# A change to a kernel

A Trainium2 kernel in raw Bass. Each change is traced through the code before it is run; then its result is given, and at the end why.

## The inputs

From the reference program:

~~~python
kernel_name = 'mk_vit_tower_d1_tok_img768_r4_f0a727'
~~~

The reference program's inputs, by name, type and shape:

~~~text
x: float32 [64, 3, 224, 224]
L0_tok_W_lin: float32 [192, 768]
L0_tok_b_lin: float32 [192]
L0_tok_cls_token: float32 [1, 192]
L0_attn_qkv_weight: float32 [576, 192]
L0_attn_proj_weight: float32 [192, 192]
L0_ffn_gate_weight: float32 [8, 192]
L0_ffn_gate_bias: float32 [8]
L0_ffn_w1: float32 [8, 128, 192]
L0_ffn_w2: float32 [8, 192, 128]
L0_ffn_w3: float32 [8, 128, 192]
L0_ffn_sw1: float32 [128, 192]
L0_ffn_sw2: float32 [192, 128]
L0_ffn_sw3: float32 [128, 192]
~~~

## The kernel

This version passes the check below. Parts that the changes do not touch are left out, as marked.

~~~python
from contextlib import ExitStack
import concourse.bass as bass
from concourse import mybir
F32 = mybir.dt.float32
F16 = mybir.dt.float16
ACT = mybir.ActivationFunctionType
ALU = mybir.AluOpType
AX = mybir.AxisListType
IMAGES = 64
CHANNELS, SIDE, GRID = 3, 224, 14
PS = SIDE // GRID
PATCHES = GRID * GRID
TOKENS = PATCHES + 1
PCHUNKS = CHANNELS * PS * PS // 128
TR = 99
SLOTS = 2 * TR
KEYS = (TR - 1, TR)
C = 192
KC = C // 2
HEADS, D = 12, 16
PAIRS = HEADS // 2
QUAD = 4
QUADS = HEADS // QUAD
HS = 64
CHUNKS = HEADS // 2
KSHIFT = D
VB = 32
EXPERTS, INTER = 8, 128
NE = EXPERTS + 1
EGROUPS = 4
TOTAL = IMAGES * TOKENS
LANES = 4
GT = 128 * LANES
FULL = TOTAL // GT
REST = (TOTAL - FULL * GT) // LANES
SX = 64.0
SW = 256.0
SS = SX * SW
SV = 16.0
SQ = 16.0
SA = 64.0
EPS = 1e-5
UNROLL = 8
HB = 8
def reached(value):
    return not isinstance(value, int) or value > 0
def settle(eng, settled):
    eng.sem_inc(settled, 1)
class Index:
    def __init__(self, i, c, unroll=UNROLL, limit=IMAGES):
        self.i, self.c, self.unroll, self.limit = i, c, unroll, limit
    def back(self, d):
        return Index(self.i, self.c - d, self.unroll, self.limit)
    @property
    def known(self):
        return isinstance(self.i, int)
    def active(self):
        return not self.known or 0 <= self.unroll * self.i + self.c < self.limit
    def times(self, per, plus=0):
        return self.i * (self.unroll * per) + (self.c * per + plus)
    def halves(self, per, plus=0):
        return self.i * (self.unroll // 2 * per) + (self.c // 2 * per + plus)
    def quarters(self, per, plus=0):
        return self.i * (self.unroll // 4 * per) + (self.c // 4 * per + plus)
    def mod(self, m):
        return self.c % m
def vit_layer(nc, xp, w_lin, bias_cls, w_qkv, w_proj, w_gate, gate_bias, w13, w2,
              ident, before4, before8, out):
    hidden_dram = nc.dram_tensor("hidden_dram", [IMAGES, TOKENS, C], F32).ap()
    with ExitStack() as ctx:
        def sb(name, shape, dt=F32):
            return ctx.enter_context(nc.sbuf_tensor(name, shape, dt))
        def sem(name):
            return ctx.enter_context(nc.semaphore(name))
        with ExitStack() as passing:
            def sa(name, shape, dt=F32):
                return passing.enter_context(nc.sbuf_tensor(name, shape, dt))
# ... lines 78 to 84 left out
            gate_hi, gate_lo = split_pair("gate", [128, 2, EXPERTS])
            w13_hi, w13_lo = split_pair("w13", [128, 2, NE, 2, INTER])
            w2_hi, w2_lo = split_pair("w2", [INTER, NE, C])
            id32 = sb("id32", [128, 128])
            biascls = sb("biascls", [TR, 2, C])
            gbias = sb("gbias", [128, LANES, EXPERTS])
            bef4 = sb("bef4", [128, EGROUPS, EGROUPS])
            bef8 = sb("bef8", [128, EXPERTS, EXPERTS])
# ... lines 93 to 98 stand in the diff
            gate_f = stage("gate_f", [128, 2, EXPERTS])
            w13_f = stage("w13_f", [128, 2, NE, 2, INTER])
            w2_f = stage("w2_f", [INTER, NE, C])
            qk_mean = stage("qk_mean", [128, 2, 2 * HEADS])
            weights = [(lin_f, w_lin), (qkv_f, w_qkv), (proj_f, w_proj), (w13_f, w13), (w2_f, w2), (gate_f, w_gate)]
            consts_a = [(id32, ident), (biascls, bias_cls)]
            consts_b = [(gbias, gate_bias), (bef4, before4), (bef8, before8)]
# ... lines 106 to 125 left out
            v = [sa(f"v{p}", [TR, 2, HEADS, VB]) for p in range(2)]
            prob = [sa(f"prob{q}", [TR, QUAD, 2, SLOTS]) for q in range(QUADS)]
            oT = [sa(f"oT{p}", [128, QUADS, SLOTS]) for p in range(2)]
            o_rden = sa("o_rden", [TR, 2, HEADS])
            o_norm = sa("o_norm", [TR, 2, 256])
# ... lines 131 to 139 stand in the diff
            "weights consts_a consts_b lin_f qkv_f proj_f w13_f w2_f gate_f qk_mean minus_half "
            "w13_hi w13_lo w2_hi w2_lo gate_hi gate_lo").split())
    (lin_hi, lin_lo, x_hi, x_lo, qkv_hi, qkv_lo, proj_hi, proj_lo, id32, biascls, eps, eps_qk, xin,
     h, stats, meanvar, h_rstd, h_lnvar, xnorm, xT_hi, xT_lo, qk_sq, qk_var, qk_lnvar, qk_rstd,
     qk_norm, qk_strips, id16, qT, kT, v, prob, oT, o_rden, o_norm, onT_hi, onT_lo, h2) = (
        bufs[n] for n in (
# ... lines 146 to 148 left out
    with ExitStack() as ctx:
        def ps(name, shape, dt=F32):
            return ctx.enter_context(nc.psum_tensor(name, shape, dt))
        ps_hid = ps("ps_hid", [128, 512])
# ... lines 153 to 160 left out
        KFIRST = HEADS * HS + KSHIFT
# ... lines 162 to 171 left out
        w_loaded = [sem(f"w_loaded{n}") for n in range(len(weights))]
        consts_a_loaded, consts_b_loaded = sem("consts_a_loaded"), sem("consts_b_loaded")
        lin_hi_done, qkv_hi_done, proj_hi_done = sem("lin_hi_done"), sem("qkv_hi_done"), sem("proj_hi_done")
        lin_split, qkv_split, proj_split = sem("lin_split"), sem("qkv_split"), sem("proj_split")
        w_centred = sem("w_centred")
        piece_hi_done, piece_copied, pieces_split = sem("piece_hi_done"), sem("piece_copied"), sem("pieces_split")
        v_zeroed, consts_set = sem("v_zeroed"), sem("consts_set")
# ... lines 179 to 181 left out
        x_in = [sem(f"x_in{p}") for p in range(3)]
        xhi_in = [sem(f"xhi_in{p}") for p in range(3)]
        xlo_done = sem("xlo_done")
        h2_out = [sem(f"h2_out{p}") for p in range(2)]
        hid_done, xT_done, qk_done, v_done = sem("hid_done"), sem("xT_done"), sem("qk_done"), sem("v_done")
        qkT_done, sc_done, av_done = sem("qkT_done"), sem("sc_done"), sem("av_done")
        otok_done, onT_done, proj_done = sem("otok_done"), sem("onT_done"), sem("proj_done")
        xThi_done, sq_done, exp_done = sem("xThi_done"), sem("sq_done"), sem("exp_done")
        qkT_out, v_set, oT_out, onThi_done = sem("qkT_out"), sem("v_set"), sem("oT_out"), sem("onThi_done")
        h_done, stats_done, mv_done = sem("h_done"), sem("stats_done"), sem("mv_done")
        xnorm_done, xTlo_done, qkvar_done, qknorm_done = (
            sem("xnorm_done"), sem("xTlo_done"), sem("qkvar_done"), sem("qknorm_done"))
        qkhi_done, qklo_done, id16_set = sem("qkhi_done"), sem("qklo_done"), sem("id16_set")
        rden_done, onorm_done, onTlo_done, h2_done = (
# ... lines 196 to 201 stand in the diff
        block = ctx.enter_context(nc.Block())
        @block.sync
        def _(sp):
            def load(n):
                q = n.mod(3)
                if reached(n.times(2, -4)):
                    sp.wait_ge(xlo_done, n.times(2, -4))
                sp.dma_start(xin[q][:], xp[n.times(1)]).then_inc(x_in[q], 16)
            def store(n):
                p = n.mod(2)
                sp.wait_ge(h2_done, n.times(1, 1))
                image = hidden_dram[n.times(1)]
                sp.dma_start(image[1:TOKENS].rearrange("(t p) c -> p t c", t=2),
                             h2[p][0:TR - 1, :, :]).then_inc(h2_out[p], 16)
                sp.dma_start(image[0:1], h2[p][TR - 1:TR, 1, :]).then_inc(h2_out[p], 16)
            def load_weight(n):
                tile, dram = weights[n]
                sp.dma_start(tile[:], dram).then_inc(w_loaded[n], 16)
            def step(k):
                if k.c == 2:
                    for n in (W_13, W_2, W_GATE):
                        load_weight(n)
                    for tile, dram in consts_b:
                        sp.dma_start(tile[:], dram).then_inc(consts_b_loaded, 16)
                if k.back(5).active():
# ... lines 227 to 232 stand in the diff
            for tile, dram in consts_a:
                sp.dma_start(tile[:], dram).then_inc(consts_a_loaded, 16)
            load(Index(0, 1))
            load_weight(W_PROJ)
            load(Index(0, 2))
            run(step)
            sp.wait_ge(consts_b_loaded, 16 * len(consts_b))
            for p in range(2):
                sp.wait_ge(h2_out[p], 32 * (IMAGES // 2))
        @block.tensor
        def _(pe):
# ... lines 244 to 249 left out
            def embed(n, part):
                hi, lo = x_hi[n.mod(3)], x_lo[n.mod(2)]
                if part == 0:
# ... lines 253 to 257 left out
                    if reached(n.times(1, -1)):
                        pe.wait_ge(v_set, n.times(1, -1))
                for j in range(4 * part, 4 * part + 4):
# ... lines 261 to 264 left out
                    last = pe.matmul(hid[:, t, :], lo[:, k, s], lin_hi[:, k, :], start=False,
# ... lines 266 to 268 left out
            def transpose_tokens(feat, src, done):
                for t in range(2):
                    for k in range(2):
                        last = pe.transpose(feat[:, k, t * TR:(t + 1) * TR], src[:, t, k * 128:(k + 1) * 128],
# ... lines 273 to 286 left out
            def values(n, embedded):
                if embedded.active():
                    pe.wait_ge(h_done, embedded.times(1, 1))
                for t in range(2):
                    last = from_xT(hid[:, t, :], t, slice(2 * C, 3 * C))
                last.then_inc(v_done, 1)
            def transpose_qk(n, t, w):
# ... lines 294 to 299 left out
                for b in range(CHUNKS):
                    last = pe.transpose(qkT_ps[:, b, :], flat[t][:, w * KFIRST + b * 128:w * KFIRST + b * 128 + 128],
                                        id16[0:TR, 0:TR])
                last.then_inc(qkT_done, 1)
            def scores(n, quad):
# ... lines 305 to 309 left out
                for m in range(2):
                    for place in range(QUAD):
                        rows = slice(HS * (place % 2), HS * (place % 2) + HS)
# ... lines 313 to 316 left out
            def attend(n, quad):
# ... lines 318 to 323 left out
                for m in range(2):
                    rows = slice(0, KEYS[m])
                    for place in range(QUAD):
                        last = pe.matmul(o_quad[VB * place:VB * place + VB, :], v[p][rows, m, QUAD * quad + place, :],
                                         prob[quad][rows, place, m, :], start=(m == 0), stop=(m == 1))
                last.then_inc(av_done, 1)
            def o_by_token(n, t, before, transposed):
# ... lines 331 to 338 left out
                for q in range(QUADS):
                    last = pe.transpose(ps_mix[0:TR, q * 128:(q + 1) * 128], oT[n.mod(2)][:, q, t * TR:(t + 1) * TR],
                                        id32[:])
                last.then_inc(otok_done, 1)
            def project(n):
# ... lines 344 to 347 left out
                for t in range(2):
                    s = slice(t * TR, (t + 1) * TR)
                    last = products(tok[:, t, :], onT_hi[:, :, s], onT_lo[:, :, s], proj_hi, proj_lo)
                last.then_inc(proj_done, 1)
            def step(k):
# ... lines 353 to 397 left out
                if n3.active():
                    scores(n3, 2)
                if k.active():
                    embed(k, 0)
# ... lines 402 to 407 stand in the diff
            def attention_weights():
                act.wait_ge(w_loaded[W_LIN], 16)
                act.activation(lin_hi[:], lin_f[:], ACT.Copy, scale=SW).then_inc(lin_hi_done, 1)
                act.wait_ge(w_centred, 4)
                act.activation(qkv_hi[:], qkv_f[:], ACT.Copy, scale=SW).then_inc(qkv_hi_done, 1)
                act.wait_ge(w_loaded[W_PROJ], 16)
                act.activation(proj_hi[:], proj_f[:], ACT.Copy, scale=SW).then_inc(proj_hi_done, 1)
            def mixture_piece(i):
# ... lines 416 to 427 left out
                act.activation(hi, f, ACT.Copy, scale=SW).then_inc(piece_hi_done, 1)
            def xT_out(n):
# ... lines 430 to 432 left out
                act.activation(xT_hi[:], x_feat, ACT.Copy, scale=SX).then_inc(xThi_done, 1)
            def square(n, t):
# ... lines 435 to 437 left out
                act.activation(qk_sq[:], qk_ps, ACT.Square, scale=1.0 / SS).then_inc(sq_done, 1)
# ... lines 439 to 443 left out
            def qk_rstds(n, t):
                act.wait_ge(qkvar_done, n.times(2, t + 1))
                act.activation(qk_lnvar[:], qk_var[:], ACT.Ln, bias=eps_qk[0:TR],
                               scale=(SS / SQ) ** 2 / D).then_inc(qkln_done, 1)
# ... lines 448 to 461 left out
            def exponent(n, quad, two):
# ... lines 463 to 467 left out
                act.activation(prob[quad][:, places].rearrange("p h m s -> p h (m s)"),
                               ps_sc[0:TR, places, 0:2 * SLOTS], ACT.Exp,
                               scale=D ** -0.5 / (SQ * SQ)).then_inc(exp_done, 1)
# ... lines 471 to 475 left out
            def step(k):
# ... lines 477 to 502 left out
                    exponent(n3, 1, 0)
                    oT_copy(n3, 0)
                    exponent(n3, 1, 1)
                if n2.active():
# ... lines 507 to 517 stand in the diff
            def remainder(lo, hi, f):
                return dve.scalar_tensor_tensor(out=lo, in0=f, scalar=SW, in1=hi, op0=ALU.mult, op1=ALU.subtract)
            def tailed_split(hi, lo, f, done):
                remainder(lo[:, 0], hi[:, 0], f[:, 0])
# ... lines 522 to 524 left out
            def attention_weights():
                dve.wait_ge(w_loaded[W_QKV], 16)
                for k in range(2):
                    qk = qkv_f[:, k, 0:2 * C].rearrange("p (h d) -> p h d", d=D)
                    dve.tensor_reduce(qk_mean[:, k, :], qk, AX.X, ALU.add).then_inc(w_centred, 1)
                dve.wait_ge(w_centred, 2)
                dve.tensor_scalar(qk_mean[:], qk_mean[:], 1.0 / D, None, ALU.mult).then_inc(w_centred, 1)
                dve.wait_ge(w_centred, 3)
                for k in range(2):
                    qk = qkv_f[:, k, 0:2 * C].rearrange("p (h d) -> p h d", d=D)
                    mean = qk_mean[:, k, :].unsqueeze(2).broadcast_to([128, 2 * HEADS, D])
                    last = dve.tensor_tensor(qk, qk, mean, ALU.subtract)
                last.then_inc(w_centred, 1)
# ... lines 538 to 555 left out
            def split(n, half_no):
                i = n.times(1)
                if half_no == 0:
                    dve.wait_ge(x_in[n.mod(3)], 16 * (i // 3 + 1))
                    dve.wait_ge(xhi_in[n.mod(3)], 16 * (i // 3 + 1))
                    if reached(n.times(1, -1)):
                        dve.wait_ge(hid_done, n.times(1, -1))
                ks = slice(3 * half_no, 3 * half_no + 3)
                dve.tensor_tensor(x_lo[n.mod(2)][:, ks, :], xin[n.mod(3)][:, ks, :], x_hi[n.mod(3)][:, ks, :],
                                  ALU.subtract).then_inc(xlo_done, 1)
# ... lines 566 to 622 left out
            def o_out(n, t):
# ... lines 624 to 628 left out
                for first, heads in ((0, HEADS), (C, HEADS - 8)):
                    last = dve.tensor_tensor(
# ... lines 631 to 645 left out
            def step(k):
# ... lines 647 to 680 left out
                    v_copy(n2)
                if n1.active():
                    norm_hidden(n1, 1)
                if k.back(-1).active():
# ... lines 685 to 690 stand in the diff
            run(step)
            dve.wait_ge(pieces_split, PIECES)
        @block.gpsimd
        def _(pool):
            def load_first(n):
                if reached(n.times(1, -2)):
                    pool.wait_ge(hid_done, n.times(1, -2))
                pool.dma_start(x_hi[n.mod(3)][:], xp[n.times(1)]).then_inc(xhi_in[n.mod(3)], 16)
# ... lines 699 to 708 left out
            for p in range(2):
                last = pool.memset(v[p][:].rearrange("p t h e -> p (t h) e")[:, :, D:D + 1], 1.0)
            last.then_inc(consts_set, 1)
            def strips_of(n, t):
                pool.wait_ge(qknorm_done, n.times(2, t + 1))
                if reached(n.times(4, 2 * t - 2)):
# ... lines 715 to 717 left out
                pool.tensor_tensor(low_once[t], qk_norm[t][:].rearrange("p (b h) d -> p b h d", b=2), high_once[t],
                                  ALU.subtract).then_inc(qklo_done, 1)
            for k in range(3, IMAGES + 3):
                if k < IMAGES:
# ... lines 722 to 736 stand in the diff
        brstd = sb("brstd", [128, T])
        bshift = sb("bshift", [128, T])
        bnorm = sb("bnorm", [128, T, C])
        y_hi = sb("y_hi", [128, T, 256], F16)
# ... lines 741 to 751 stand in the diff
        cmp4 = sb("cmp4", [128, T, G, G])
        eq4 = sb("eq4", [128, T, G, G])
        rank4 = sb("rank4", [128, T, G])
        chosen4 = sb("chosen4", [128, T, G])
        drop4 = sb("drop4", [128, T, G])
        masked = sb("masked", [128, T, E])
        cmp8 = sb("cmp8", [128, T, E, E])
        eq8 = sb("eq8", [128, T, E, E])
        rank8 = sb("rank8", [128, T, E])
        wsel = sb("wsel", [128, T, E])
        den = sb("den", [128, T])
        rden = sb("rden", [128, T])
        comb = [sb(f"comb{p}", [128, T, E]) for p in range(2)]
        ps_h1 = [ps(f"ps_h1{b}", [128, 512]) for b in range(2)]
# ... lines 766 to 851 stand in the diff
                    pe.wait_ge(mul_done, g.times(NE, e - 1))
                banks = (ps_h1[b][:, 0:N], ps_h3[b][:, 0:N])
                y_hi, y_lo = yT_hi[p][:, :, 0:N], yT_lo[p][:, :, 0:N]
                for w, bank in enumerate(banks):
                    pe.matmul(bank, w13_hi[:, 0, e, w, :], y_hi[:, 0], start=True, stop=False)
                    pe.matmul(bank, w13_hi[:, 0, e, w, :], y_lo[:, 0], start=False, stop=False)
                    pe.matmul(bank, w13_lo[:, 0, e, w, :], y_hi[:, 0], start=False, stop=False)
                    pe.matmul(bank, w13_hi[:, 1, e, w, :], y_hi[:, 1], start=False, stop=False)
                for w, bank in enumerate(banks):
                    rows = slice(64 * w, 64 * w + 64)
                    last = pe.matmul(bank, w13_lo[rows, 1, e, w, :], y_lo[rows, 1], start=False, stop=True)
                last.then_inc(inner_done, 1)
            def outer_products(g, e):
                R, b = rows_of(g), e % 3
                pe.wait_ge(inlo_done, g.times(NE, e + 1))
                for half_no in range(2):
                    if reached(g.times(2 * NE, 2 * e + half_no - 1)):
                        pe.wait_ge(acc_done, g.times(2 * NE, 2 * e + half_no - 1))
                    for u in range(2):
                        t = 2 * half_no + u
                        s = slice(t * R, (t + 1) * R)
                        dst = ps_y[half_no][0:R, u * C:(u + 1) * C]
                        pe.matmul(dst, in_hi[b][:, s], w2_hi[:, e, :], start=True, stop=False)
                        pe.matmul(dst, in_hi[b][:, s], w2_lo[:, e, :], start=False, stop=False)
# ... lines 876 to 882 stand in the diff
                    inner_products(g, e)
                    if e > 1:
                        outer_products(g, e - 2)
# ... lines 886 to 919 stand in the diff
                if reached(g.times(NE, e - 1)):
                    act.wait_ge(mul_done, g.times(NE, e - 1))
                act.activation(act1[b][:, 0:N], ps_h1[b][:, 0:N], ACT.Silu, scale=1.0 / SS).then_inc(silu_done, 1)
            def inner_first(g, e):
                N, b = T * rows_of(g), e % 3
                act.wait_ge(mul_done, g.times(NE, e + 1))
# ... lines 926 to 962 stand in the diff
                R, p = rows_of(g), g.mod(2)
                r = slice(0, R)
                n = [ROUTE_PARTS[part_no]]
                def then(ins):
# ... lines 967 to 984 left out
                if part_no == 0:
                    dve.wait_ge(tanh_done, g.times(1, 1))
# ... lines 987 to 1005 left out
                if part_no == 5:
# ... lines 1007 to 1011 left out
                    dve.tensor_tensor(comb[p][r], wsel[r], rden[r].unsqueeze(2).broadcast_to([R, T, E]),
                                      ALU.mult).then_inc(route_done, 1)
                assert n[0] == ROUTE_PARTS[part_no + 1]
            def multiply(g, e):
                N, b = T * rows_of(g), (g.c + e) % 2
                dve.wait_ge(silu_done, g.times(NE, e + 1))
                if reached(g.times(NE, e - 2)):
                    dve.wait_ge(inlo_done, g.times(NE, e - 2))
                dve.scalar_tensor_tensor(out=inner[e % 3][:, 0:N], in0=ps_h3[b][:, 0:N], scalar=SA / SS,
                                         in1=act1[b][:, 0:N], op0=ALU.mult, op1=ALU.mult).then_inc(mul_done, 1)
            def accumulate(g, e):
                R, p = rows_of(g), g.mod(2)
# ... lines 1024 to 1027 left out
                before = hin[g.mod(3)] if e == 0 else acc[p]
                if reached(g.times(2 * NE, 2 * e)):
                    dve.wait_ge(acc_done, g.times(2 * NE, 2 * e))
                for half_no in range(2):
                    dve.wait_ge(y_done, g.times(2 * NE, 2 * e + half_no + 1))
                    if e < EXPERTS:
                        for u in range(2):
                            t = 2 * half_no + u
                            last = dve.scalar_tensor_tensor(
                                out=acc[p][0:R, t, :], in0=ps_y[half_no][0:R, u * C:(u + 1) * C],
                                scalar=comb[p][0:R, t, e:e + 1], in1=before[0:R, t, :],
                                op0=ALU.mult, op1=ALU.add)
                    else:
                        two = acc[p][0:R, 2 * half_no:2 * half_no + 2, :].rearrange("p t c -> p (t c)")
                        last = dve.scalar_tensor_tensor(out=two, in0=ps_y[half_no][0:R, 0:2 * C],
# ... lines 1043 to 1057 stand in the diff
                    multiply(g, e)
                    if e > 1:
# ... lines 1060 to 1069 stand in the diff
                        route(following, 3)
                if not following.active():
                    accumulate(g, NE - 2)
                    accumulate(g, NE - 1)
            run(body)
# ... lines 1075 to 1094 stand in the diff
                if e + 1 < NE or g.back(-1).active():
                    pool.wait_ge(silu_done, g.times(NE, e + 2))
# ... lines 1097 to 1123 stand in the diff
           L0_ffn_sw3):
    import numpy as np
    import concourse.bacc as bacc
    from concourse.bass_utils import run_bass_kernel_spmd
    pixels = np.asarray(x).reshape(IMAGES, CHANNELS, GRID, PS, GRID, PS).transpose(0, 1, 3, 5, 2, 4)
    pixels = pixels.reshape(IMAGES, PCHUNKS, 128, PATCHES).transpose(0, 2, 1, 3)
    xp = np.zeros((IMAGES, 128, PCHUNKS, SLOTS), np.float32)
# ... lines 1131 to 1147 left out
    def before(m):
# ... lines 1149 to 1162 left out
~~~

## The check

Each version is built for the chip and then run in the instruction-level simulator with its race detector on. The run must end, and the outputs must be finite and agree with the reference within bounds. A version can fail by a data race, a semaphore race, a deadlock, NaN or inf, wrong values, a read of memory that it has not written, or a refusal by the build. The simulator fills memory that was never written with NaN and refuses most reads of bytes that still belong to an earlier tile.

## Change 1, to the kernel above

~~~diff
--- before.py
+++ after.py
@@ -93,6 +93,7 @@
             eps = sb("eps", [128, 1])
             minus_half = sb("minus_half", [128, LANES])
             eps_qk = sb("eps_qk", [128, 1])
+            rows = MixtureRows(nc, hidden_dram, out, sem, sb, minus_half, gate_hi, gate_lo)
             lin_f = stage("lin_f", [128, PCHUNKS, C])
             qkv_f = stage("qkv_f", [128, 2, 3 * C])
             proj_f = stage("proj_f", [128, 2, C])
@@ -131,9 +132,9 @@
             onT_hi = sa("onT_hi", [128, 2, SLOTS], F16)
             onT_lo = sa("onT_lo", [128, 2, SLOTS], F16)
             h2 = [sa(f"h2{p}", [TR, 2, C]) for p in range(2)]
-            phase_a(nc, xp, hidden_dram, sem, locals())
-        phase_b(nc, hidden_dram, out, sem, sb, locals())
-def phase_a(nc, xp, hidden_dram, sem, bufs):
+            phase_a(nc, xp, hidden_dram, sem, rows, locals())
+        phase_b(nc, out, sem, sb, rows, locals())
+def phase_a(nc, xp, hidden_dram, sem, rows, bufs):
     (weights, consts_a, consts_b, lin_f, qkv_f, proj_f, w13_f, w2_f, gate_f, qk_mean, minus_half,
      w13_hi, w13_lo, w2_hi, w2_lo, gate_hi, gate_lo) = (
         bufs[n] for n in (
@@ -196,6 +197,9 @@
             sem("rden_done"), sem("onorm_done"), sem("onTlo_done"), sem("h2_done"))
         hln_done, hrstd_done, qkln_done, qkrstd_done = (
             sem("hln_done"), sem("hrstd_done"), sem("qkln_done"), sem("qkrstd_done"))
+        def b_group(g):
+            return Index(0, g, 2, rows.GROUPS_B)
+        ps_gate = ps_hid[:, 2 * C:512]
         def run(step):
             for k in range(IMAGES + 5):
                 step(Index(0, k))
@@ -227,6 +231,13 @@
                     store(k.back(5))
                 if k.back(-3).active():
                     load(k.back(-3))
+                if k.c == IMAGES - 6:
+                    for p in range(2):
+                        sp.wait_ge(h2_out[p], 32 * 4)
+                    for g in range(3):
+                        rows.load(sp, b_group(g))
+                if k.c in (IMAGES + 1, IMAGES + 2):
+                    rows.transposes(sp, b_group(0), k.c - IMAGES - 1)
             load_weight(W_LIN)
             load(Index(0, 0))
             load_weight(W_QKV)
@@ -402,6 +413,8 @@
                 if n4.active():
                     o_by_token(n4, 1, n5, n2)
             run(step)
+            pe.wait_ge(v_set, IMAGES)
+            rows.gate(pe, b_group(0), ps_gate)
         @block.scalar
         def _(act):
             act.preload_act_table_set("natural_log_exp_and_others")
@@ -507,11 +520,16 @@
                     qT_copy(n2, 0)
                 if 0 <= k.c - FIRST_PIECE < PIECES:
                     mixture_piece(k.c - FIRST_PIECE)
+                if k.c in (IMAGES, IMAGES + 1):
+                    rows.normalise(act, b_group(0), k.c - IMAGES)
+                if k.c == IMAGES + 3:
+                    act.preload_act_table_set("silu_and_others")
             attention_weights()
             act.wait_ge(consts_a_loaded, 16 * len(consts_a))
             act.activation(id16[:], id32[:], ACT.Copy).then_inc(id16_set, 1)
             act.wait_ge(consts_set, 1)
             run(step)
+            rows.gate_out(act, b_group(0), ps_gate)
         @block.vector
         def _(dve):
             settled = sem("dve_settled_a")
@@ -685,6 +703,12 @@
                     split(k.back(-1), 0)
                 if k.c == 0:
                     attention_weights()
+                if k.c in (IMAGES - 3, IMAGES - 2):
+                    rows.stats_of(dve, b_group(0), k.c - IMAGES + 3)
+                if k.c in (IMAGES + 2, IMAGES + 3):
+                    if k.c == IMAGES + 2:
+                        dve.wait_ge(rows.bneg_done, 1)
+                    rows.stats_of(dve, b_group(1), k.c - IMAGES - 2)
             dve.wait_ge(lin_hi_done, 1)
             remainder(lin_lo[:], lin_hi[:], lin_f[:]).then_inc(lin_split, 1)
             split(Index(0, 0), 0)
@@ -722,15 +746,16 @@
                     load_first(Index(0, k))
                 strips_of(Index(0, k - 3), 0)
                 strips_of(Index(0, k - 3), 1)
-def phase_b(nc, hidden_dram, out, sem, sb, bufs):
-    w13_hi, w13_lo, w2_hi, w2_lo, gate_hi, gate_lo, gbias, bef4, bef8, minus_half = (
-        bufs[n] for n in "w13_hi w13_lo w2_hi w2_lo gate_hi gate_lo gbias bef4 bef8 minus_half".split())
-    with ExitStack() as ctx:
-        def ps(name, shape, dt=F32):
-            return ctx.enter_context(nc.psum_tensor(name, shape, dt))
+                if k == IMAGES - 1:
+                    rows.rstds(pool, b_group(0))
+                if k in (IMAGES + 1, IMAGES + 2):
+                    rows.rest_of(pool, b_group(0), k - IMAGES - 1)
+            rows.rstds(pool, b_group(1))
+class MixtureRows:
+    def __init__(self, nc, hidden_dram, out, sem, sb, minus_half, gate_hi, gate_lo):
         T, E, G = LANES, EXPERTS, EGROUPS
         hin = [sb(f"hin{p}", [128, T, C]) for p in range(3)]
-        acc = [sb(f"acc{p}", [128, T, C]) for p in range(2)]
+        half = sb("half", [128, T, E])
         bstats = sb("bstats", [128, T, 6])
         bmv = sb("bmv", [128, T, 2])
         bvareps = sb("bvareps", [128, T])
@@ -741,11 +766,143 @@
         y_lo = sb("y_lo", [128, T, 256], F16)
         yT_hi = [sb(f"yT_hi{p}", [128, 2, GT], F16) for p in range(3)]
         yT_lo = [sb(f"yT_lo{p}", [128, 2, GT], F16) for p in range(3)]
+        h_in = [sem(f"h_in{p}") for p in range(3)]
+        yT_in = [sem(f"yT_in{p}") for p in range(3)]
+        inner_done, acc_done = sem("inner_done"), sem("acc_done")
+        yhi_done, bst_done, bmv_done = sem("yhi_done"), sem("bst_done"), sem("bmv_done")
+        bnorm_done, ylo_done = sem("bnorm_done"), sem("ylo_done")
+        bve_done, brstd_done, bshift_done, bneg_done = (
+            sem("bve_done"), sem("brstd_done"), sem("bshift_done"), sem("bneg_done"))
+        gate_done, tanh_done = sem("gate_done"), sem("tanh_done")
+        bstat_settled, brest_settled = sem("bstat_settled"), sem("brest_settled")
+        tokens_in = hidden_dram.rearrange("n t c -> (n t) c")
+        tokens_out = out.rearrange("n t c -> (n t) c")
+        LAST = FULL
+        GROUPS_B = FULL + 1
+        def rows_of(g):
+            return REST if g.known and g.i * 2 + g.c == LAST else 128
+        def full(dram):
+            return dram[0:FULL * GT].rearrange("(g p t) c -> g p t c", p=128, t=T)
+        def part(dram, g):
+            if rows_of(g) == 128:
+                return full(dram)[g.times(1)]
+            return dram[FULL * GT:TOTAL].rearrange("(p t) c -> p t c", t=T)
+        def load(sp, g):
+            p = g.mod(3)
+            if reached(g.times(2 * NE, 2 - 6 * NE)):
+                sp.wait_ge(acc_done, g.times(2 * NE, 2 - 6 * NE))
+            sp.dma_start(hin[p][0:rows_of(g)], part(tokens_in, g)).then_inc(h_in[p], 16)
+        def transposes(sp, g, half_no):
+            R, p = rows_of(g), g.mod(3)
+            sp.wait_ge(ylo_done, g.times(2, half_no + 1))
+            if half_no == 0 and reached(g.times(NE, -2 * NE)):
+                sp.wait_ge(inner_done, g.times(NE, -2 * NE))
+            for t in (2 * half_no, 2 * half_no + 1):
+                s = slice(t * R, (t + 1) * R)
+                sp.dma_start_transpose(yT_hi[p][:, :, s], y_hi[0:R, t, :]).then_inc(yT_in[p], 16)
+                sp.dma_start_transpose(yT_lo[p][:, :, s], y_lo[0:R, t, :]).then_inc(yT_in[p], 16)
+        def normalise(act, g, half_no):
+            R, p = rows_of(g), g.mod(3)
+            ts = slice(2 * half_no, 2 * half_no + 2)
+            act.wait_ge(bneg_done, g.times(1, 1))
+            if reached(g.times(2, half_no - 1)):
+                act.wait_ge(ylo_done, g.times(2, half_no - 1))
+            for t in (2 * half_no, 2 * half_no + 1):
+                last = act.activation(bnorm[0:R, t, :], hin[p][0:R, t, :], ACT.Identity,
+                                      scale=brstd[0:R, t:t + 1], bias=bshift[0:R, t:t + 1])
+            last.then_inc(bnorm_done, 1)
+            act.wait_ge(bnorm_done, g.times(2, half_no + 1))
+            if half_no == 0 and reached(g.times(1)):
+                before = g.back(1)
+                act.wait_ge(yT_in[before.mod(3)], 32 * T * (before.c // 3 + 1))
+            act.activation(y_hi[0:R, ts, 0:C], bnorm[0:R, ts, :], ACT.Copy)
+            act.activation(y_hi[0:R, ts, C:256], bnorm[0:R, ts, 128:C], ACT.Copy).then_inc(yhi_done, 1)
+        def stats_of(dve, g, half_no):
+            R, p = rows_of(g), g.mod(3)
+            if half_no == 0:
+                dve.wait_ge(h_in[p], 16 * (g.c // 3 + 1))
+            ts = (2 * half_no, 2 * half_no + 1)
+            for t in ts:
+                dve.bn_stats(bstats[0:R, t, :], hin[p][0:R, t, :]).then_inc(bst_done, 1)
+            dve.wait_ge(bst_done, g.times(T, 2 * half_no + 2))
+            settle(dve, bstat_settled)
+            for t in ts:
+                dve.bn_aggr(bmv[0:R, t, :], bstats[0:R, t, :]).then_inc(bmv_done, 1)
+        def rstds(pool, g):
+            R = rows_of(g)
+            pool.wait_ge(bmv_done, g.times(T, T))
+            settle(pool, brest_settled)
+            pool.tensor_scalar(bvareps[0:R], bmv[0:R, :, 1], EPS, 1.0 / SX ** 2,
+                               ALU.add, ALU.mult).then_inc(bve_done, 1)
+            pool.wait_ge(bve_done, g.times(1, 1))
+            pool.tensor_tensor(brstd[0:R], bvareps[0:R], minus_half[0:R], ALU.pow).then_inc(brstd_done, 1)
+            pool.wait_ge(brstd_done, g.times(1, 1))
+            settle(pool, brest_settled)
+            pool.tensor_tensor(bshift[0:R], bmv[0:R, :, 0], brstd[0:R], ALU.mult).then_inc(bshift_done, 1)
+            pool.wait_ge(bshift_done, g.times(1, 1))
+            settle(pool, brest_settled)
+            pool.tensor_scalar(bshift[0:R], bshift[0:R], -1.0, None, ALU.mult).then_inc(bneg_done, 1)
+        def rest_of(pool, g, half_no):
+            R = rows_of(g)
+            ts = slice(2 * half_no, 2 * half_no + 2)
+            pool.wait_ge(yhi_done, g.times(2, half_no + 1))
+            pool.tensor_tensor(y_lo[0:R, ts, 0:C], bnorm[0:R, ts, :], y_hi[0:R, ts, 0:C], ALU.subtract)
+            pool.tensor_tensor(y_lo[0:R, ts, C:256], bnorm[0:R, ts, 128:C], y_hi[0:R, ts, C:256],
+                               ALU.subtract).then_inc(ylo_done, 1)
+        def gate(pe, g, bank):
+            R, p = rows_of(g), g.mod(3)
+            pe.wait_ge(yT_in[p], 32 * T * (g.c // 3 + 1))
+            if reached(g.times(1)):
+                pe.wait_ge(tanh_done, g.times(1))
+            for t in range(T):
+                s = slice(t * R, (t + 1) * R)
+                dst = bank[0:R, t * E:(t + 1) * E]
+                pe.matmul(dst, yT_hi[p][:, 0, s], gate_hi[:, 0], start=True, stop=False)
+                pe.matmul(dst, yT_hi[p][:, 0, s], gate_lo[:, 0], start=False, stop=False)
+                pe.matmul(dst, yT_lo[p][:, 0, s], gate_hi[:, 0], start=False, stop=False)
+                pe.matmul(dst, yT_hi[p][:, 1, s], gate_hi[:, 1], start=False, stop=False)
+                last = pe.matmul(dst, yT_lo[p][:, 1, s], gate_lo[:, 1], start=False, stop=True)
+            last.then_inc(gate_done, 1)
+        def gate_out(act, g, bank):
+            R = rows_of(g)
+            act.wait_ge(gate_done, g.times(1, 1))
+            act.activation(half[0:R], bank[0:R, 0:T * E].rearrange("p (t e) -> p t e", e=E), ACT.Tanh,
+                           scale=0.5 / SS).then_inc(tanh_done, 1)
+        self.hin = hin
+        self.y_hi = y_hi
+        self.y_lo = y_lo
+        self.yT_hi = yT_hi
+        self.yT_lo = yT_lo
+        self.yT_in = yT_in
+        self.inner_done = inner_done
+        self.acc_done = acc_done
+        self.bneg_done = bneg_done
+        self.rows_of = rows_of
+        self.part = part
+        self.tokens_out = tokens_out
+        self.GROUPS_B = GROUPS_B
+        self.half, self.gate_done, self.tanh_done = half, gate_done, tanh_done
+        self.gate, self.gate_out = gate, gate_out
+        self.load = load
+        self.transposes = transposes
+        self.normalise = normalise
+        self.stats_of = stats_of
+        self.rstds = rstds
+        self.rest_of = rest_of
+def phase_b(nc, out, sem, sb, rows, bufs):
+    w13_hi, w13_lo, w2_hi, w2_lo, gate_hi, gate_lo, gbias, bef4, bef8, minus_half = (
+        bufs[n] for n in "w13_hi w13_lo w2_hi w2_lo gate_hi gate_lo gbias bef4 bef8 minus_half".split())
+    hin, y_hi, y_lo, yT_hi, yT_lo, yT_in, inner_done, acc_done, rows_of, part, tokens_out, GROUPS_B = (
+        rows.hin, rows.y_hi, rows.y_lo, rows.yT_hi, rows.yT_lo, rows.yT_in, rows.inner_done, rows.acc_done, rows.rows_of, rows.part, rows.tokens_out, rows.GROUPS_B)
+    with ExitStack() as ctx:
+        def ps(name, shape, dt=F32):
+            return ctx.enter_context(nc.psum_tensor(name, shape, dt))
+        T, E, G = LANES, EXPERTS, EGROUPS
+        acc = [sb(f"acc{p}", [128, T, C]) for p in range(2)]
         act1 = [sb(f"act1{p}", [INTER, GT]) for p in range(2)]
         inner = [sb(f"inner{p}", [INTER, GT]) for p in range(3)]
         in_hi = [sb(f"in_hi{p}", [INTER, GT], F16) for p in range(3)]
         in_lo = [sb(f"in_lo{p}", [INTER, GT], F16) for p in range(3)]
-        half = sb("half", [128, T, E])
         score = sb("score", [128, T, E])
         biased = sb("biased", [128, T, E])
         gsum = sb("gsum", [128, T, G])
@@ -766,86 +923,38 @@
         ps_h3 = [ps(f"ps_h3{b}", [128, 512]) for b in range(2)]
         ps_y = [ps(f"ps_y{b}", [128, 512]) for b in range(2)]
         ps_gate = ps("ps_gate", [128, 512])
-        h_in = [sem(f"h_in{p}") for p in range(3)]
-        yT_in = [sem(f"yT_in{p}") for p in range(3)]
         acc_out = [sem(f"acc_out{p}") for p in range(2)]
-        gate_done, inner_done, y_done = sem("gate_done"), sem("inner_done"), sem("y_done")
-        yhi_done, tanh_done, silu_done, inhi_done = (
-            sem("yhi_done"), sem("tanh_done"), sem("silu_done"), sem("inhi_done"))
-        bst_done, bmv_done, bnorm_done, ylo_done = (
-            sem("bst_done"), sem("bmv_done"), sem("bnorm_done"), sem("ylo_done"))
+        y_done = sem("y_done")
+        half, gate_done, tanh_done = rows.half, rows.gate_done, rows.tanh_done
+        silu_done, inhi_done = sem("silu_done"), sem("inhi_done")
         route_step, route_done = sem("route_step"), sem("route_done")
-        mul_done, inlo_done, acc_done = sem("mul_done"), sem("inlo_done"), sem("acc_done")
-        bve_done, brstd_done, bshift_done, bneg_done = (
-            sem("bve_done"), sem("brstd_done"), sem("bshift_done"), sem("bneg_done"))
-        tokens_in = hidden_dram.rearrange("n t c -> (n t) c")
-        tokens_out = out.rearrange("n t c -> (n t) c")
-        LAST = FULL
-        GROUPS_B = FULL + 1
-        def rows_of(g):
-            return REST if g.known and g.i * 2 + g.c == LAST else 128
-        def full(dram):
-            return dram[0:FULL * GT].rearrange("(g p t) c -> g p t c", p=128, t=T)
-        def part(dram, g):
-            if rows_of(g) == 128:
-                return full(dram)[g.times(1)]
-            return dram[FULL * GT:TOTAL].rearrange("(p t) c -> p t c", t=T)
+        mul_done, inlo_done = sem("mul_done"), sem("inlo_done")
         def run(body):
             for g in range(GROUPS_B):
                 body(Index(0, g, 2, GROUPS_B))
         block = ctx.enter_context(nc.Block())
         @block.sync
         def _(sp):
-            def load(g):
-                p = g.mod(3)
-                if reached(g.times(2 * NE, 2 - 6 * NE)):
-                    sp.wait_ge(acc_done, g.times(2 * NE, 2 - 6 * NE))
-                sp.dma_start(hin[p][0:rows_of(g)], part(tokens_in, g)).then_inc(h_in[p], 16)
             def store(g):
                 p = g.mod(2)
                 sp.wait_ge(acc_done, g.times(2 * NE, 2 * NE))
                 sp.dma_start(part(tokens_out, g), acc[p][0:rows_of(g)]).then_inc(acc_out[p], 16)
-            def transposes(g, half_no):
-                R, p = rows_of(g), g.mod(3)
-                sp.wait_ge(ylo_done, g.times(2, half_no + 1))
-                if half_no == 0 and reached(g.times(NE, -2 * NE)):
-                    sp.wait_ge(inner_done, g.times(NE, -2 * NE))
-                for t in (2 * half_no, 2 * half_no + 1):
-                    s = slice(t * R, (t + 1) * R)
-                    sp.dma_start_transpose(yT_hi[p][:, :, s], y_hi[0:R, t, :]).then_inc(yT_in[p], 16)
-                    sp.dma_start_transpose(yT_lo[p][:, :, s], y_lo[0:R, t, :]).then_inc(yT_in[p], 16)
-            for g in range(3):
-                load(Index(0, g, 2, GROUPS_B))
-            for g in range(2):
-                transposes(Index(0, g, 2, GROUPS_B), 0)
-                transposes(Index(0, g, 2, GROUPS_B), 1)
+            second = Index(0, 1, 2, GROUPS_B)
+            rows.transposes(sp, second, 0)
+            rows.transposes(sp, second, 1)
             def body(g):
                 ahead = g.back(-2)
                 if g.back(-3).active():
-                    load(g.back(-3))
+                    rows.load(sp, g.back(-3))
                 if ahead.active():
-                    transposes(ahead, 0)
-                    transposes(ahead, 1)
+                    rows.transposes(sp, ahead, 0)
+                    rows.transposes(sp, ahead, 1)
                 store(g)
             run(body)
             sp.wait_ge(acc_out[0], 16 * (FULL // 2 + 1))
             sp.wait_ge(acc_out[1], 16 * (FULL // 2))
         @block.tensor
         def _(pe):
-            def gate(g):
-                R, p = rows_of(g), g.mod(3)
-                pe.wait_ge(yT_in[p], 32 * T * (g.c // 3 + 1))
-                if reached(g.times(1)):
-                    pe.wait_ge(tanh_done, g.times(1))
-                for t in range(T):
-                    s = slice(t * R, (t + 1) * R)
-                    dst = ps_gate[0:R, t * E:(t + 1) * E]
-                    pe.matmul(dst, yT_hi[p][:, 0, s], gate_hi[:, 0], start=True, stop=False)
-                    pe.matmul(dst, yT_hi[p][:, 0, s], gate_lo[:, 0], start=False, stop=False)
-                    pe.matmul(dst, yT_lo[p][:, 0, s], gate_hi[:, 0], start=False, stop=False)
-                    pe.matmul(dst, yT_hi[p][:, 1, s], gate_hi[:, 1], start=False, stop=False)
-                    last = pe.matmul(dst, yT_lo[p][:, 1, s], gate_lo[:, 1], start=False, stop=True)
-                last.then_inc(gate_done, 1)
             def inner_products(g, e):
                 N, p, b = T * rows_of(g), g.mod(3), (g.c + e) % 2
                 if reached(g.times(NE, e - 1)):
@@ -876,7 +985,6 @@
                         last = pe.matmul(dst, in_lo[b][:, s], w2_hi[:, e, :], start=False, stop=True)
                     last.then_inc(y_done, 1)
             first = Index(0, 0, 2, GROUPS_B)
-            gate(first)
             def body(g):
                 following = g.back(-1)
                 for e in range(NE):
@@ -886,34 +994,13 @@
                     elif g.back(1).active():
                         outer_products(g.back(1), e + NE - 2)
                     if e == 3 and following.active():
-                        gate(following)
+                        rows.gate(pe, following, ps_gate)
                 if not following.active():
                     outer_products(g, NE - 2)
                     outer_products(g, NE - 1)
             run(body)
         @block.scalar
         def _(act):
-            def normalise(g, half_no):
-                R, p = rows_of(g), g.mod(3)
-                ts = slice(2 * half_no, 2 * half_no + 2)
-                act.wait_ge(bneg_done, g.times(1, 1))
-                if reached(g.times(2, half_no - 1)):
-                    act.wait_ge(ylo_done, g.times(2, half_no - 1))
-                for t in (2 * half_no, 2 * half_no + 1):
-                    last = act.activation(bnorm[0:R, t, :], hin[p][0:R, t, :], ACT.Identity,
-                                          scale=brstd[0:R, t:t + 1], bias=bshift[0:R, t:t + 1])
-                last.then_inc(bnorm_done, 1)
-                act.wait_ge(bnorm_done, g.times(2, half_no + 1))
-                if half_no == 0 and reached(g.times(1)):
-                    before = g.back(1)
-                    act.wait_ge(yT_in[before.mod(3)], 32 * T * (before.c // 3 + 1))
-                act.activation(y_hi[0:R, ts, 0:C], bnorm[0:R, ts, :], ACT.Copy)
-                act.activation(y_hi[0:R, ts, C:256], bnorm[0:R, ts, 128:C], ACT.Copy).then_inc(yhi_done, 1)
-            def gate_out(g):
-                R = rows_of(g)
-                act.wait_ge(gate_done, g.times(1, 1))
-                act.activation(half[0:R], ps_gate[0:R, 0:T * E].rearrange("p (t e) -> p t e", e=E), ACT.Tanh,
-                               scale=0.5 / SS).then_inc(tanh_done, 1)
             def silu(g, e):
                 N, b = T * rows_of(g), (g.c + e) % 2
                 act.wait_ge(inner_done, g.times(NE, e + 1))
@@ -926,37 +1013,22 @@
                 if reached(g.times(2 * NE, 2 * e - 4)):
                     act.wait_ge(y_done, g.times(2 * NE, 2 * e - 4))
                 act.activation(in_hi[b][:, 0:N], inner[b][:, 0:N], ACT.Copy).then_inc(inhi_done, 1)
-            first = Index(0, 0, 2, GROUPS_B)
-            second = first.back(-1)
-            normalise(first, 0)
-            normalise(first, 1)
-            normalise(second, 0)
-            normalise(second, 1)
-            gate_out(first)
+            second = Index(0, 1, 2, GROUPS_B)
             def body(g):
                 following, ahead = g.back(-1), g.back(-2)
                 for e in range(NE):
                     silu(g, e)
                     inner_first(g, e)
+                    if g.c == 0 and e in (1, 2):
+                        rows.normalise(act, second, e - 1)
                     if e in (5, 6) and ahead.active():
-                        normalise(ahead, e - 5)
+                        rows.normalise(act, ahead, e - 5)
                     if e == 3 and following.active():
-                        gate_out(following)
+                        rows.gate_out(act, following, ps_gate)
             run(body)
         @block.vector
         def _(dve):
             settled = sem("dve_settled_b")
-            def stats_of(g, half_no):
-                R, p = rows_of(g), g.mod(3)
-                if half_no == 0:
-                    dve.wait_ge(h_in[p], 16 * (g.c // 3 + 1))
-                ts = (2 * half_no, 2 * half_no + 1)
-                for t in ts:
-                    dve.bn_stats(bstats[0:R, t, :], hin[p][0:R, t, :]).then_inc(bst_done, 1)
-                dve.wait_ge(bst_done, g.times(T, 2 * half_no + 2))
-                settle(dve, settled)
-                for t in ts:
-                    dve.bn_aggr(bmv[0:R, t, :], bstats[0:R, t, :]).then_inc(bmv_done, 1)
             ROUTE_STEPS = 19
             ROUTE_PARTS = (0, 3, 7, 11, 13, 15, ROUTE_STEPS)
             def route(g, part_no):
@@ -1043,15 +1115,6 @@
                                                         scalar=1.0 / (SA * SW), in1=two,
                                                         op0=ALU.mult, op1=ALU.add)
                     last.then_inc(acc_done, 1)
-            first = Index(0, 0, 2, GROUPS_B)
-            second = first.back(-1)
-            for half_no in range(2):
-                stats_of(first, half_no)
-            dve.wait_ge(bneg_done, 1)
-            for half_no in range(2):
-                stats_of(second, half_no)
-            for part_no in range(4):
-                route(first, part_no)
             def body(g):
                 following, ahead = g.back(-1), g.back(-2)
                 for e in range(NE):
@@ -1060,10 +1123,16 @@
                         accumulate(g, e - 2)
                     elif g.back(1).active():
                         accumulate(g.back(1), e + NE - 2)
-                    if e < 2:
+                    if g.c == 0 and e < 2:
+                        route(g, 2 * e)
+                        route(g, 2 * e + 1)
+                    elif e < 2:
                         route(g, e + 4)
+                    if g.c == 0 and e == 1:
+                        route(g, 4)
+                        route(g, 5)
                     if e in (1, 2) and ahead.active():
-                        stats_of(ahead, e - 1)
+                        rows.stats_of(dve, ahead, e - 1)
                     if e in (4, 5, 6) and following.active():
                         route(following, e - 4)
                     if e == 8 and following.active():
@@ -1075,20 +1144,6 @@
         @block.gpsimd
         def _(pool):
             settled = sem("pool_settled_b")
-            def rstds(g):
-                R = rows_of(g)
-                pool.wait_ge(bmv_done, g.times(T, T))
-                settle(pool, settled)
-                pool.tensor_scalar(bvareps[0:R], bmv[0:R, :, 1], EPS, 1.0 / SX ** 2,
-                                   ALU.add, ALU.mult).then_inc(bve_done, 1)
-                pool.wait_ge(bve_done, g.times(1, 1))
-                pool.tensor_tensor(brstd[0:R], bvareps[0:R], minus_half[0:R], ALU.pow).then_inc(brstd_done, 1)
-                pool.wait_ge(brstd_done, g.times(1, 1))
-                settle(pool, settled)
-                pool.tensor_tensor(bshift[0:R], bmv[0:R, :, 0], brstd[0:R], ALU.mult).then_inc(bshift_done, 1)
-                pool.wait_ge(bshift_done, g.times(1, 1))
-                settle(pool, settled)
-                pool.tensor_scalar(bshift[0:R], bshift[0:R], -1.0, None, ALU.mult).then_inc(bneg_done, 1)
             def inner_rest(g, e):
                 N, b = T * rows_of(g), e % 3
                 pool.wait_ge(inhi_done, g.times(NE, e + 1))
@@ -1097,27 +1152,16 @@
                 settle(pool, settled)
                 pool.tensor_tensor(in_lo[b][:, 0:N], inner[b][:, 0:N], in_hi[b][:, 0:N],
                                    ALU.subtract).then_inc(inlo_done, 1)
-            def rest_of(g, half_no):
-                R = rows_of(g)
-                ts = slice(2 * half_no, 2 * half_no + 2)
-                pool.wait_ge(yhi_done, g.times(2, half_no + 1))
-                pool.tensor_tensor(y_lo[0:R, ts, 0:C], bnorm[0:R, ts, :], y_hi[0:R, ts, 0:C], ALU.subtract)
-                pool.tensor_tensor(y_lo[0:R, ts, C:256], bnorm[0:R, ts, 128:C], y_hi[0:R, ts, C:256],
-                                   ALU.subtract).then_inc(ylo_done, 1)
-            first, second = Index(0, 0, 2, GROUPS_B), Index(0, 1, 2, GROUPS_B)
-            rstds(first)
-            rest_of(first, 0)
-            rest_of(first, 1)
-            rstds(second)
-            rest_of(second, 0)
-            rest_of(second, 1)
+            second = Index(0, 1, 2, GROUPS_B)
             def body(g):
                 for e in range(NE):
                     inner_rest(g, e)
+                    if g.c == 0 and e in (2, 3):
+                        rows.rest_of(pool, second, e - 2)
                     if e == 3 and g.back(-2).active():
-                        rstds(g.back(-2))
+                        rows.rstds(pool, g.back(-2))
                     if e in (6, 7) and g.back(-2).active():
-                        rest_of(g.back(-2), e - 6)
+                        rows.rest_of(pool, g.back(-2), e - 6)
             run(body)
 def kernel(x, L0_tok_W_lin, L0_tok_b_lin, L0_tok_cls_token, L0_attn_qkv_weight, L0_attn_proj_weight,
            L0_ffn_gate_weight, L0_ffn_gate_bias, L0_ffn_w1, L0_ffn_w2, L0_ffn_w3, L0_ffn_sw1, L0_ffn_sw2,
~~~

### Trace

1. Hunks, in order.
- Outer setup: builds `MixtureRows` from `sb`/`sem` before the `stage` buffers; `rows` is passed to both phases.
- phase_a head: `b_group`; `ps_gate = ps_hid[:, 2 * C:512]`.
- SP: at k=58 waits on `h2_out`, then loads groups 0..2; at k=65, 66 transposes group 0.
- PE: after `run`, waits `v_set` 64, then gate(0).
- ACT: normalise(0) at k=64, 65; silu table set at k=67; gate_out(0) after `run`.
- DVE: stats(0) at k=61, 62; stats(1) at k=66, 67.
- Pool: rstds(0) at k=63, rest_of(0) at k=65, 66, rstds(1) last.
- phase_b: prologues removed; group 1 normalise at e=1, 2, its rest_of at e=2, 3, its transposes at SP start; route(0) packed into e=0, 1.

2. Space. New during phase A: hin 3*3072=9216, half 128, bstats 96, bmv 32, three 16-byte tiles 48, bnorm 3072, y_hi+y_lo 4096, yT 6*2048=12288. Sum 28976 bytes per partition. The phase A total cannot be formed, since lines 78-84 and 106-125 are left out. The large parts (w13, w2, stages, prob, v, oT, h2, weights, x tiles) come to roughly 132 KB without these 28976 bytes, which is below 208 KiB; the remaining tiles are not summed here. The `sb` calls precede the first `stage`, so later phase B tiles cannot overlap them. Phase B's own contents are the same set as before.

3. Hidden rows. Groups 0..2 read tokens 0..1535; 1535 // 197 = 7, so images 0..7, four per parity. `sp.wait_ge(h2_out[p], 32 * 4)` counts two DMAs of 16 for each image: 128 is exactly images 0,2,4,6 or 1,3,5,7. Could a later store's increments fill the count? At k=58 stores up to 53 have been issued. An h2 slot is rewritten only after its previous store; that wait is in left-out lines, but `h2` has two slots. With that chain, store(52) is causally after 32*26=832 on its semaphore, and 128 is a boundary between images. The count is clean, and in-flight stores touch other DRAM rows.

4. Loads. `g.times(18, 2-54)` for g=0,1,2 gives -52, -34, -16: no wait, and hin is untouched before. h_in reaches 16 each. In phase B, load(3) waits acc_done 54-52=2, unchanged.

5. Stats on DVE. k=61 waits h_in[0] 16; bst_done waits 2 then 4; bmv_done reaches 4. At k=66 DVE waits bneg_done 1, so Pool has read bmv before group 1's aggregates overwrite it. bst_done waits are 6 and 8, and bmv_done ends at 8.

6. Does rstds(0) block anything DVE needs at k=62? Pool k=63 first issues load_first(63), which split(63) in DVE step 62 needs, then strips_of(60), then the bmv_done 4 wait. DVE step 62 can need strips up to 59, which are ahead of the wait. No cycle appears. `minus_half` is still set in left-out lines of phase A. Pool at k=63 is far downstream of `consts_set` through ACT's wait and the work chain.

7. ACT k=64: bneg_done 1 comes from Pool k=63. ACT k=64 also handles qT_copy(62), needing strips_of(62), which Pool issues at k=65 before rest_of(0,0). rest_of waits yhi_done 1 from the end of ACT 64. ACT 65 needs strips_of(63), at Pool k=66, after rest_of half 0, whose yhi has already arrived. Pool then waits yhi 2 from the end of ACT 65. The lockstep resolves. range(3, 67) includes 65 and 66.

8. SP k=65: store(60), then ylo_done 1; k=66: store(61), then ylo_done 2. h2(63) at DVE step 68 needs store(61), issued before the second stall; h2(62) needs store(60), before the first. Neither Pool 65 nor 66 needs a later store. The transposes are all on the SP queue, so only one crossbar stream exists. yT_in[0] gets 8*16=128, the value `32 * T` asks for.

9. Gate in ps_hid. Columns 384..415 of the hid bank, and each `start=True` clears the bits (not the data) of the whole bank, so no hid group may be open; and PE's writes must be ordered after the last read of this bank by another engine. PE's earlier hid matmuls are finished groups. v_copy(63) at DVE step 65 is the last reader of values, and `pe.wait_ge(v_set, IMAGES)` covers it. Is another view, such as `tok`, in this bank? Its definition is left out; o_by_token names `ps_mix`, and printed `embed` guards hid only with v_set. No printed line puts project there. Within gate, each t finishes its five matmuls before the next clears the bits.

10. gate_hi and gate_lo previously crossed a block boundary, with `dve.wait_ge(pieces_split, PIECES)` before it. Now PE reads them inside phase A, with no pieces_split wait. Who orders them? ACT writes hi with piece_hi_done, and DVE splits lo. The printed Pool loop contains only loads, strips and rows work. DVE is strict FIFO according to the Trainium skill's TensorE page, and v_copy(63) follows the splits if they end before step 65. Weights arrive from k=2; FIRST_PIECE, PIECES and the piece order are in left-out lines. The v_set wait, plus the yT_in chain from ACT 65, then carries the order, subject to that range.

11. ACT tables. The silu set is loaded at the end of k=67, when n3=64 is inactive; exponents on n3 ended at k=66. Steps after it hold copies. Tanh and Silu were already used by phase B. Identity in normalise is a table filler in the natural-log set, which covers k=64, 65.

12. gate_out(0) waits gate_done 1, and `half` now persists into phase B. PE's loop, including project(63), is issued before gate, so DVE step 68 is not starved.

13. rstds(1) overwrites brstd/bshift. Pool has waited yhi_done 2 in rest_of(0,1); ACT had waited bnorm_done 2 before that increment, so its reads are over. It waits bmv_done 8 from DVE 67, which needs nothing from Pool after k=66.

14. Phase B, g=0. ACT e=1: normalise(1,0) waits bneg 2 (met), ylo 1, yT_in[0] 128 (met). Pool e=2: rest_of(1,0), e=3: rest_of(1,1), then rstds(2), which is after yhi 4, so group 1's brstd is consumed. SP waits ylo 3, 4 then fills yT[1]. PE at e=3 issues inner(0,3), outer(0,1), then gate(1). The Pool e=3 predecessor needs inner_rest(3), from inner_products(0,3), already issued. outer(0,1) needs acc_done 1 and 2 from accumulate(0,0), at DVE e=2. No cycle.

15. Route(0): e=0 gives parts 0, 1; e=1 gives 2, 3, 4, 5. accumulate(0,0) starts at e=2, after route_done. For g=1: parts 0..3 from `following` at e=4,5,6,8, parts 4,5 at e=0,1. Each part runs once, in order. gate_out(1) rewrites half after ACT's mul_done 4 wait; multiply(0,3) follows route(0).

16. stats_of(2) at g=0, e=1 rewrites bmv. Its reader rstds(1) ended in the preceding block. Names: `half`, `tanh_done`, `gate_done`, `acc`, `hin` are all bound in phase_b. The local `rows = slice(...)` sits inside `scores`, `attend` and `inner_products`, none of which call `rows.` methods.

17. Weighing. No certain fault is found. The riskiest new access is PE's phase A gate: it reads gate_hi/gate_lo and reuses the hid bank, closed by `pe.wait_ge(v_set, IMAGES)` provided the unseen piece schedule ends early. Next come the SBUF total and the unseen h2 slot wait. The forecast is a pass.

Verdict before the run: it passes the check (chance of passing: 80 in 100).

### Result

The version deadlocked.

~~~text
DeadlockException: Deadlock detected!
simulate(): machine quiescent with 6 timeline(s) still parked — deadlock:
  Core 0: ACT waits for PE, PE waits for SP, SP waits for PL, PL waits for ACT.
  Core 0: ACT is stuck at I-27141 (Activation, kernel.py:869): gate_done (Sem117) is 1 and must be >= 2. PE I-20821 (Matmult, kernel.py:864) would add 1, but comes 20 instructions after I-20801, where PE is stuck; 23 more instructions would add to it.
  Core 0: PE is stuck at I-20801 (EventSemaphore, just before kernel.py:860): yT_in1 (Sem104) is 64 and must be >= 128. SP I-20376 (DmaTransposeAnt, kernel.py:802) would add 16, but SP is stuck at it; 59 more instructions would add to it.
  Core 0: SP is stuck at I-20376 (DmaTransposeAnt, kernel.py:802): ylo_done (Sem112) is 3 and must be >= 4. PL I-32477 (TensorTensor, kernel.py:850) would add 1, but comes 3 instructions after I-32473, where PL is stuck; 46 more instructions would add to it.
  Core 0: PL is stuck at I-32473 (EventSemaphore, just before kernel.py:1153): silu_done (Sem189) is 4 and must be >= 5. ACT I-27144 (Activation, kernel.py:1009) would add 1, but comes 2 instructions after I-27141, where ACT is stuck; 220 more instructions would add to it.
  Core 0: DVE is stuck at I-28940 (EventSemaphore, just before kernel.py:1092): silu_done (Sem189) is 4 and must be >= 5. ACT I-27144 (Activation, kernel.py:1009) would add 1, but comes 2 instructions after I-27141, where ACT is stuck; 220 more instructions would add to it.
~~~

## Trying a fix

The message closes a ring in phase B, group 0. In Pool step e=3, `inner_rest(g, e)` comes before `rows.rest_of(pool, second, e - 2)`. It waits `silu_done` for `g.times(NE, e + 2)`, which is 5. ACT gives the fifth in `silu(g, 4)`, behind `gate_out` of group 1 at e=3, stuck on `gate_done` 2. PE's gate waits `yT_in1` 128, has 64, and SP's second half waits `ylo_done` 4, which that same `rest_of` would give. The change's `e in (2, 3)` set this off; step 14 overlooked the silu wait. A repair must issue both halves before Pool needs silu 5. Pool e=1 and e=2 do: they need silu 3 and 4, the first behind normalise half 0 and the second behind both halves, and both ahead of `gate_out`. The later groups' `rest_of` at 6 and 7 has no such ring.

~~~diff
--- before.py
+++ after.py
@@ -1157,6 +1157,6 @@
                 for e in range(NE):
                     inner_rest(g, e)
-                    if g.c == 0 and e in (2, 3):
-                        rows.rest_of(pool, second, e - 2)
+                    if g.c == 0 and e in (1, 2):
+                        rows.rest_of(pool, second, e - 1)
                     if e == 3 and g.back(-2).active():
                         rows.rstds(pool, g.back(-2))
~~~

At Pool e=2, `silu_done` 4 needs only `inner_products(0, 3)`, which PE issues before its gate, so `ylo_done` reaches 4 and SP can finish `yT_in1`. ACT's `yT_in` wait before `yhi_done` still guards `y_lo`, and `rstds(2)` at e=3 still follows the `yhi_done` 4 wait. No count or space changes. The remaining risk is a race in later groups or at the new phase boundary that the deadlock hid; a pass is likely. Chance of passing: 87 in 100.

The patched version passed the check.

The run confirms that the ring is gone; the patched version was not run on a chip. It cures the fault and drops no part of the change. "A repair must issue both halves before Pool needs silu 5" is too strong: moving `gate` of group 1 past `inner_products(0,4)` on PE and its `gate_out` past `silu(0,4)` on ACT would also break the ring. "Needs only `inner_products(0, 3)`" is false: `inner_first(0,2)`, ahead on ACT, waits `mul_done` 3.

## Why change 1 failed

A wait on an in-order engine holds back everything issued behind it, so work that the wait's producer needs before it can give the counted increment has to stand ahead of it. The rule comes from the code's issue order. Before the change, both `rest_of` halves of group 1 stood in Pool's prologue, ahead of any `silu_done` wait. A chip would hang too (not run): the Trainium skill's page on debugging hangs names unsatisfiable semaphore waits as a cause.

The trace in hindsight. Step 14 went wrong. It said that the Pool predecessor "needs inner_rest(3), from inner_products(0,3), already issued" and closed with "No cycle." It took `inner_rest(g, e)` to need only work of expert e. The look-ahead is printed in the kernel listing, on lines that lie between two hunks of the diff: `if e + 1 < NE or g.back(-1).active():` followed by `pool.wait_ge(silu_done, g.times(NE, e + 2))`. Set beside `if e == 3 and following.active():` in ACT's body, it shows the cycle before any run. One expert earlier the same wait is met by `silu(0,3)`, which ACT issues ahead of `gate_out`. That is why half 0 got through in the failing version, and why the patched version can place half 1 there.

The byte sum in step 2 holds on recount, and so do the handshakes of phase A in steps 3 to 9 as far as their lines are printed.

To carry over. When prologue work is moved into a steady loop, evaluate every wait that now precedes it on its engine, including waits that look one iteration ahead, and follow the consumer chain back to the engine that must give that later increment.
